# A change to a kernel

A Trainium2 kernel in raw Bass. Each change is traced through the code before it is run; then its result is given, and at the end why.

## The reference

~~~python
import numpy as np
import jax
import jax.numpy as jnp
def _softmax(x, axis=-1):
    return jax.nn.softmax(x, axis=axis)
def _gelu(x):
    return jax.nn.gelu(x, approximate=True)
def _silu(x):
    return jax.nn.silu(x)
def _sigmoid(x):
    return jax.nn.sigmoid(x)
def _layernorm(x, axis=-1, eps=1e-05):
    m = jnp.mean(x, axis=axis, keepdims=True)
    v = jnp.var(x, axis=axis, keepdims=True)
    return (x - m) / jnp.sqrt(v + eps)
def _scatter_add(tgt, idx, src, axis=0):
    return tgt.at[idx].add(src)
def _segment_sum(src, seg, n):
    return jax.ops.segment_sum(src, seg, n)
kernel_name = 'mk_hybrid_d1_jaxref_r4_621779'
def setup_inputs(seed: int=0):
    np.random.seed(seed)
    _w = jnp.asarray
    def _L0_attn_a_setup():
        import jax, jax.numpy as jnp
        import numpy as np
        NUM_HEADS = 16
        HIDDEN = 256
        HEAD_DIM = HIDDEN // NUM_HEADS
        GROUP_SIZE = 64
        def _attention(q, k, v, head_dim):
            scores = jnp.einsum('bghqd,bghkd->bghqk', q, k) / head_dim ** 0.5
            w = jax.nn.softmax(scores, axis=-1)
            return jnp.einsum('bghqk,bghkd->bghqd', w, v)
        key = jax.random.key(seed)
        k1, k2, k3 = jax.random.split(key, 3)
        hidden_states = jax.random.normal(k1, (2, 2048, HIDDEN), dtype=jnp.float32)
        w_qkv = jax.random.normal(k2, (3 * HIDDEN, HIDDEN), dtype=jnp.float32) * 0.02
        b_qkv = jax.random.normal(k3, (3 * HIDDEN,), dtype=jnp.float32) * 0.02
        return {'hidden_states': hidden_states, 'w_qkv': w_qkv, 'b_qkv': b_qkv}
    _L0_attn_a_in = _L0_attn_a_setup()
    def _L0_attn_b_setup():
        import jax, jax.numpy as jnp
        import numpy as np
        HIDDEN = 256
        HEADS = 16
        BATCH = 2
        SEQ = 512
        key = jax.random.key(seed)
        k1, k2, k3 = jax.random.split(key, 3)
        x = jax.random.normal(k1, (BATCH, SEQ, HIDDEN), dtype=jnp.float32)
        w_qkv = jax.random.normal(k2, (3 * HIDDEN, HIDDEN), dtype=jnp.float32)
        w_o = jax.random.normal(k3, (HIDDEN, HIDDEN), dtype=jnp.float32)
        return {'x': x, 'w_qkv': w_qkv, 'w_o': w_o}
    _L0_attn_b_in = _L0_attn_b_setup()
    def _L0_ffn_setup():
        import jax, jax.numpy as jnp
        import numpy as np
        key = jax.random.key(seed)
        k1, k2, k3, k4 = jax.random.split(key, 4)
        B, T, M = (4, 512, 256)
        E, F = (16, 1024)
        x = jax.random.normal(k1, (B, T, M), dtype=jnp.float32) * 0.02
        Wg = jax.random.normal(k2, (M, E), dtype=jnp.float32) * 0.02
        w1 = jax.random.normal(k3, (E, M, F), dtype=jnp.float32) * 0.02
        w2 = jax.random.normal(k4, (E, F, M), dtype=jnp.float32) * 0.02
        return {'x': x, 'Wg': Wg, 'w1': w1, 'w2': w2}
    _L0_ffn_in = _L0_ffn_setup()
    _d = {'L0_attn_a_hidden_states': _L0_attn_a_in['hidden_states'], 'L0_attn_a_w_qkv': _L0_attn_a_in['w_qkv'], 'L0_attn_a_b_qkv': _L0_attn_a_in['b_qkv'], 'L0_attn_b_w_qkv': _L0_attn_b_in['w_qkv'], 'L0_attn_b_w_o': _L0_attn_b_in['w_o'], 'L0_ffn_Wg': _L0_ffn_in['Wg'], 'L0_ffn_w1': _L0_ffn_in['w1'], 'L0_ffn_w2': _L0_ffn_in['w2']}
    _x0 = _d['L0_attn_a_hidden_states']
    _d['L0_attn_a_hidden_states'] = jax.random.normal(jax.random.fold_in(jax.random.key(seed), 1), (16, 1024, 256), dtype=_x0.dtype)
    del _x0
    return _d
def reference(L0_attn_a_hidden_states, L0_attn_a_w_qkv, L0_attn_a_b_qkv, L0_attn_b_w_qkv, L0_attn_b_w_o, L0_ffn_Wg, L0_ffn_w1, L0_ffn_w2):
    def _L0_attn_a_ref(hidden_states, w_qkv, b_qkv):
        import jax, jax.numpy as jnp
        import numpy as np
        NUM_HEADS = 16
        HIDDEN = 256
        HEAD_DIM = HIDDEN // NUM_HEADS
        GROUP_SIZE = 64
        def _attention(q, k, v, head_dim):
            scores = jnp.einsum('bghqd,bghkd->bghqk', q, k) / head_dim ** 0.5
            w = jax.nn.softmax(scores, axis=-1)
            return jnp.einsum('bghqk,bghkd->bghqd', w, v)
        b, n, _ = hidden_states.shape
        h, d, G = (NUM_HEADS, HEAD_DIM, GROUP_SIZE)
        ng = n // G
        half = G // 2
        qkv = hidden_states @ w_qkv.T + b_qkv
        qkv = qkv.reshape(b, n, 3, h, d).transpose(2, 0, 3, 1, 4)
        q, k, v = (qkv[0], qkv[1], qkv[2])
        def grp(x):
            return x.reshape(b, h, ng, G, d).transpose(0, 2, 1, 3, 4)
        q, k, v = (grp(q), grp(k), grp(v))
        q1, q2 = (q[:, :, :, :half], q[:, :, :, half:])
        k1, k2 = (k[:, :, :, :half], k[:, :, :, half:])
        v1, v2 = (v[:, :, :, :half], v[:, :, :, half:])
        q2 = jnp.roll(q2, -half, axis=2)
        k2 = jnp.roll(k2, -half, axis=2)
        v2 = jnp.roll(v2, -half, axis=2)
        out1 = _attention(q1, k1, v1, d)
        out2 = _attention(q2, k2, v2, d)
        out = jnp.concatenate([out1, out2], axis=3)
        out = jnp.concatenate([out[:, :, :, :half], jnp.roll(out[:, :, :, half:], half, axis=2)], axis=3)
        out = out.transpose(0, 2, 1, 3, 4).reshape(b, n, h * d)
        return out
    def _L0_attn_b_ref(x, w_qkv, w_o):
        import jax, jax.numpy as jnp
        import numpy as np
        HIDDEN = 256
        HEADS = 16
        BATCH = 2
        SEQ = 512
        b, s, hid = x.shape
        heads = HEADS
        d = hid // heads
        qkv = x @ w_qkv.T * hid ** (-0.5)
        qkv = qkv.reshape(b, s, 3, heads, d)
        q = jnp.transpose(qkv[:, :, 0], (0, 2, 1, 3))
        k = jnp.transpose(qkv[:, :, 1], (0, 2, 1, 3))
        v = jnp.transpose(qkv[:, :, 2], (0, 2, 1, 3))
        scores = jnp.einsum('bhqd,bhkd->bhqk', q, k) * d ** (-0.5)
        attn = jax.nn.softmax(scores, axis=-1) * (s / np.sqrt(s - 1.0))
        out = jnp.einsum('bhqk,bhkd->bhqd', attn, v) * s ** (-0.5)
        out = jnp.transpose(out, (0, 2, 1, 3)).reshape(b, s, hid)
        return out @ w_o.T * hid ** (-0.5)
    def _L0_ffn_ref(x, Wg, w1, w2):
        import jax, jax.numpy as jnp
        import numpy as np
        d = x.shape[-1]
        xr = x.reshape(-1, d)
        S = xr.shape[0]
        E = Wg.shape[1]
        C = (S + E - 1) // E
        gate = jax.nn.softmax(xr @ Wg, axis=-1)
        idx = jnp.argmax(gate, axis=1)
        gates_s = jnp.take_along_axis(gate, idx[:, None], axis=1)[:, 0]
        onehot = jax.nn.one_hot(idx, E, dtype=jnp.int32)
        loc = jnp.sum((jnp.cumsum(onehot, axis=0) - 1) * onehot, axis=1)
        valid = loc < C
        loc_pad = jnp.minimum(loc, C)
        dispatched = jnp.zeros((E, C + 1, d), dtype=x.dtype).at[idx, loc_pad].set(xr)
        dispatched = dispatched[:, :C]
        h = jax.nn.relu(jnp.einsum('ecm,emf->ecf', dispatched, w1))
        expert_out = jnp.einsum('ecf,efm->ecm', h, w2)
        gathered = expert_out[idx, jnp.minimum(loc, C - 1)]
        combined = gathered * (gates_s * valid.astype(x.dtype))[:, None]
        return combined.reshape(x.shape)
    x = L0_attn_a_hidden_states
    x = x + _L0_attn_a_ref(_layernorm(x, axis=-1), L0_attn_a_w_qkv, L0_attn_a_b_qkv)
    x = x + _L0_ffn_ref(_layernorm(x, axis=-1), L0_ffn_Wg, L0_ffn_w1, L0_ffn_w2)
    x = x + _L0_attn_b_ref(_layernorm(x, axis=-1), L0_attn_b_w_qkv, L0_attn_b_w_o)
    x = x + _L0_ffn_ref(_layernorm(x, axis=-1), L0_ffn_Wg, L0_ffn_w1, L0_ffn_w2)
    return x
_drawn_inputs = setup_inputs
def setup_inputs(seed=0):
    import zlib
    import numpy as np
    out = dict(_drawn_inputs(seed))
    spreads = {}
    factors = {}
    for name, (base, spread) in spreads.items():
        noise = np.random.default_rng([zlib.crc32(name.encode()), seed]).standard_normal(out[name].shape)
        drawn = base * np.exp(spread * noise) if base else spread * noise
        out[name] = jnp.asarray(drawn.astype(out[name].dtype))
    for name, factor in factors.items():
        out[name] = (out[name] * factor).astype(out[name].dtype)
    return out
~~~

## The kernel

This version passes the check below. Parts that the changes do not touch are left out, as marked.

~~~python
from contextlib import ExitStack
import concourse.bass as bass
from concourse import mybir
ALU = mybir.AluOpType
ACT = mybir.ActivationFunctionType
AX_X = mybir.AxisListType.X
F32 = mybir.dt.float32
F32R = mybir.dt.float32r
BF16 = mybir.dt.bfloat16
U32 = mybir.dt.uint32
EPS = 1e-5
def tools(nc, ctx, stage):
    own = []
    def sb(name, shape, dt):
        return ctx.enter_context(nc.sbuf_tensor(f"{stage}_{name}", shape, dt))
    def ps(name, shape):
        return ctx.enter_context(nc.psum_tensor(f"{stage}_{name}", shape, F32))
    def sem(name):
        own.append(nc.alloc_semaphore(f"{stage}_{name}"))
        return own[-1]
# ... lines 21 to 25 left out
def row(view, g):
    if isinstance(g, int):
        return view[g]
    letters = "a b c d e"[:2 * (len(view.shape) - 1) - 1]
    return view[bass.ds(g, 1)].rearrange(f"o {letters} -> (o {letters[0]}){letters[1:]}")
def after(eng, sem, value):
    if isinstance(value, int) and value <= 0:
        return
    eng.wait_ge(sem, value)
# ... lines 35 to 45 left out
    def __init__(self, eng, sem, per, before=0):
        self.eng, self.sem, self.per, self.before, self.n = eng, sem, per, before, 0
# ... lines 48 to 57 left out
    last = None
    products = [p for a_hi, a_lo, b_hi, b_lo in operands for p in ((a_hi, b_hi), (a_hi, b_lo), (a_lo, b_hi))]
    for n, (a, b) in enumerate(products):
        last = nc.tensor.matmul(out, a, b, start=start and n == 0, stop=stop and n == len(products) - 1, **kw)
    return last
class Shared:
    def __init__(self, nc, ctx):
        self.ident = ctx.enter_context(nc.sbuf_tensor("ident", [128, 128], F32))
# ... lines 66 to 77 left out
    def settle(self, eng):
        eng.sem_inc(self.settled, 1)
def window_attention_stage(nc, T, x, wT, bias, att):
    N, D = x.shape
    G = 512
    NG = N // G
    H, HD, W = 16, 16, 32
# ... lines 85 to 87 left out
    with ExitStack() as ctx:
        sb, ps, sem = tools(nc, ctx, "a")
        X = [sb(f"x{s}", [128, 4, D], F32) for s in range(2)]
# ... lines 91 to 101 left out
        OT = [sb(f"oT{s}", [128, 4, 128], F32) for s in range(2)]
        O = [sb(f"o{s}", [128, H, HD], F32) for s in range(2)]
# ... lines 104 to 109 left out
        rden = sb("rden", [128, H], F32)
# ... lines 111 to 119 left out
        psO = ps("psO", [128, 4, 128])
        psX = ps("psX", [128, 4, 4, 32])
        w_loaded, w_hi_ready, w_split, set_up = sem("w_loaded"), sem("w_hi_ready"), sem("w_split"), sem("set_up")
        x_loaded, att_stored = [sem("x_loaded0"), sem("x_loaded1")], [sem("att_stored0"), sem("att_stored1")]
# ... lines 124 to 128 left out
        pv_done, oT_ready, turned = sem("pv_done"), sem("oT_ready"), sem("turned")
        o_ready, o_used, dve_seq, pool_seq = sem("o_ready"), sem("o_used"), sem("dve_seq"), sem("pool_seq")
        first_keys_ready = sem("first_keys_ready")
        var_ready = sem("var_ready")
        mx_ready, rden_ready = sem("mx_ready"), sem("rden_ready")
# ... lines 134 to 394 left out
        def _(pe):
# ... lines 396 to 416 left out
            def scores(g, s, t):
# ... lines 418 to 423 left out
                for c in range(2):
                    for w in range(4):
                        tok = slice(128 * t + 32 * w, 128 * t + 32 * w + 32)
                        for r in range(2):
                            rows = slice(64 * r, 64 * r + 64)
# ... lines 429 to 431 left out
            def values(g, s, t):
                n = 4 * g + t
                if t == 0:
                    pe.wait_ge(proj_taken, 8 * g + 8)
                pe.wait_ge(pt_ready, 4 * n + 4)
                after(pe, oT_ready, n)
                for c in range(4):
                    for h in range(4):
                        last = nc.tensor.matmul(psO[32 * h:32 * h + 32, c, :], VA[s][:, t, 4 * c + h, :], PT[t % 2][:, 8 * (c % 2) + 4 * (c // 2) + h, :],
                                                start=True, stop=True)
                last.then_inc(pv_done, 1)
# ... lines 443 to 484 left out
def routing_stage(nc, T, R, stage, x, Wg, att=None, x_out=None):
    N, D = x.shape
    E, C, CH = R.E, R.C, R.columns
    TI = 8
    G = 128 * TI
# ... lines 490 to 495 left out
    XB = 3 if att is None else 2
# ... lines 497 to 499 left out
    with ExitStack() as ctx:
        sb, ps, sem = tools(nc, ctx, stage)
        X = [sb(f"x{r}", [128, TI, D], F32) for r in range(XB)]
# ... lines 503 to 539 left out
        rows = sb("rows", [128, 128], F32)
# ... lines 541 to 547 left out
        psE = ps("psE", [128, G // 4])
# ... lines 549 to 555 left out
        x_loaded = [sem(f"x_loaded{r}") for r in range(XB)]
# ... lines 557 to 590 left out
        def _(pool):
# ... lines 592 to 617 left out
            def entries(g):
# ... lines 619 to 621 left out
                for v in range(2):
                    nc.gpsimd.tensor_tensor(entry[s][:, :, v], onehot[s][:].unsqueeze(3).broadcast_to([128, TI, E, CE]),
                                            what[s][:, v].unsqueeze(2).broadcast_to([128, TI, E, CE]), ALU.mult).then_inc(entry_ready, 1)
# ... lines 625 to 630 left out
        def _(act):
            def normalise(q):
                act.wait_ge(shift_ready, q + 1)
                after(act, xT_done, q - 1)
                for t in range(TI):
                    last = nc.scalar.activation(XN[q % 2][:, t, :], XO[q % 3][:, t, :], ACT.Identity,
                                                bias=shift[q % 2][:, t:t + 1], scale=rstd[q % 2][:, t:t + 1])
                last.then_inc(xn_ready, 1)
            def take_transposed(q):
                act.wait_ge(xT_done, q + 1)
                after(act, by_expert_done, q - 1)
                nc.scalar.activation(xT[q % 2][:], psT[:], ACT.Copy).then_inc(xT_ready, 1)
            def take_by_expert(q):
                act.wait_ge(by_expert_done, q + 1)
                after(act, logits_done, q)
                nc.scalar.activation(logits_by_expert[:], psE[:], ACT.Copy).then_inc(by_expert_taken, 1)
# ... lines 647 to 657 left out
        def _(dve):
# ... lines 659 to 661 left out
            def add_attention(q):
                dve.wait_ge(x_loaded[q % XB], 16 * (q // XB + 1))
# ... lines 664 to 669 left out
            def measure(q, t):
                if t == 0:
# ... lines 672 to 674 left out
                    else:
                        dve.wait_ge(x_loaded[q % XB], 16 * (q // XB + 1))
# ... lines 677 to 683 left out
            def choose(g, ahead):
# ... lines 685 to 694 left out
                nc.vector.tensor_tensor(below[:].rearrange("p (j h) e -> p j h e", h=2), by_tile,
                                        halves(mx).unsqueeze(3).broadcast_to([128, TI // 2, 2, E]), ALU.subtract).then_inc(below_ready, 1)
# ... lines 697 to 718 left out
            def encode(g):
# ... lines 720 to 724 left out
                nc.vector.reciprocal(share[:], total[:]).then_inc(share_ready, 1)
# ... lines 726 to 739 left out
                nc.vector.tensor_tensor(what[s][:, 1], in_column[:], wide(share[:]), ALU.mult).then_inc(codes_ready, 1)
                after(dve, table_done, g - 1)
                nc.vector.tensor_tensor(in_row[s][:], rows[:].unsqueeze(1).broadcast_to([128, TI, 128]),
                                        place_row[:].unsqueeze(2).broadcast_to([128, TI, 128]), ALU.is_equal).then_inc(in_row_ready, 1)
# ... lines 744 to 819 left out
def expert_stage(nc, T, R, stage, x, w1, w2):
    N = x.shape[0]
    E, D, F = w1.shape
    C = R.C
    G = 512 if C % 1024 == 0 else C // 2
# ... lines 825 to 827 left out
    with ExitStack() as ctx:
        sb, ps, sem = tools(nc, ctx, stage)
# ... lines 830 to 847 left out
        Y = [sb(f"y{s}", [128, TI, D], F32) for s in range(2)]
        psT = ps("psT", [128, 2, 512])
        psH = [ps(f"psH{s}", [128, 512]) for s in range(2)]
        psE = [ps(f"psE{s}", [128, 4, D]) for s in range(2)]
# ... lines 852 to 859 left out
        def load_weights(sp, e):
            sp.dma_start(w1_raw[:], row(w1.rearrange("e (k p) f -> e p k f", p=128), e)).then_inc(w_loaded, 16)
            sp.dma_start(w2_raw[:], row(w2.rearrange("e (f p) d -> e p f d", p=128), e)).then_inc(w_loaded, 16)
        QUARTERS = [(w1_raw, w1_hi, w1_lo, 0), (w1_raw, w1_hi, w1_lo, 1), (w2_raw, w2_hi, w2_lo, 0), (w2_raw, w2_hi, w2_lo, 1)]
# ... lines 864 to 917 left out
        def _(act):
# ... lines 919 to 921 left out
            def split_x_hi(g, s):
                act.wait_ge(xT_done, g + 1)
                after(act, h_done, NF * (g - 1))
                nc.scalar.activation(xhi[s][:], psT[:, :, 0:G], ACT.Copy).then_inc(hi_ready, 1)
            def split_w_hi(s, e, c):
# ... lines 927 to 929 left out
                raw, hi, _, part = QUARTERS[c]
                nc.scalar.activation(quarter(hi[s], part), quarter(raw, part), ACT.Copy).then_inc(hi_written, 1)
# ... lines 932 to 950 left out
        def _(dve):
# ... lines 952 to 966 left out
            def normalise(g, q):
                dve.wait_ge(std_ready, g + 1)
                nc.vector.reciprocal(rstd[:], std[:]).then_inc(rstd_ready, 1)
                dve.wait_ge(rstd_ready, g + 1)
                after(dve, xT_done, g)
                for t in range(TI):
                    last = nc.vector.tensor_scalar(XN[:, t, :], XG[q][:, t, :], mv[:, t, 0:1], rstd[:, t:t + 1], ALU.subtract, ALU.mult)
                last.then_inc(xn_ready, 1)
# ... lines 975 to 977 left out
            def split_w_lo(s, e, c):
                dve.wait_ge(hi_written, 4 * e + c + 1)
                raw, hi, lo, part = QUARTERS[c]
# ... lines 981 to 1025 left out
            for t in range(TI):
# ... lines 1027 to 1030 left out
                nc.vector.scalar_tensor_tensor(out=Y[1][:, t, :], in0=psE[1][:, t, :], scalar=gate[q][:, t:t + 1],
                                               in1=XG[q][:, t, :], op0=ALU.mult, op1=ALU.add).then_inc(last_y_ready, 1)
# ... lines 1033 to 1075 left out
def projection_stage(nc, T, stage, x, wT, qk, v):
    N, D = x.shape
    G = 512
    NG = N // G
    H, HD = 16, 16
# ... lines 1081 to 1083 left out
    with ExitStack() as ctx:
        sb, ps, sem = tools(nc, ctx, stage)
        X = [sb(f"x{s}", [128, 4, D], F32) for s in range(2)]
# ... lines 1087 to 1103 left out
        x_loaded, qkv_stored = [sem(f"x_loaded{s}") for s in range(2)], [sem(f"qkv_stored{s}") for s in range(2)]
# ... lines 1105 to 1112 left out
        def _(sp):
            sp.dma_start(X[0][:], xg_[0, 0]).then_inc(x_loaded[0], 16)
            sp.dma_start(w_raw[:], wT.rearrange("(k p) n -> p k n", p=128)).then_inc(w_loaded, 16)
            sp.dma_start(X[1][:], xg_[1, 0]).then_inc(x_loaded[1], 16)
            def store_qkv(g, s, i):
                half = slice(G * s, G * s + G)
                sp.wait_ge(qk_lo_ready, 4 * g + 4)
                for part in range(2):
                    cs = slice(2 * part, 2 * part + 2)
                    for r, buf in ((2 * part, QKH), (2 * part + 1, QKL)):
                        sp.dma_start(row(qkb, i)[r, :, half].rearrange("(c p) n -> p c n", p=128), buf[s][:, cs, :].bitcast(F32)).then_inc(qkv_stored[s], 16)
                sp.wait_ge(v_ready, 2 * g + 2)
                sp.dma_start(row(vb[s], i), VA[s][:]).then_inc(qkv_stored[s], 16)
            def group(g, s, i):
                if next_is_there(g, 2):
                    sp.wait_ge(xn_ready, g + 1)
                    sp.dma_start(X[s][:], row(xg_[s], i + 1)).then_inc(x_loaded[s], 16)
# ... lines 1130 to 1136 left out
        def _(pool):
            for s in range(2):
                nc.gpsimd.memset(VA[s][:, :, :, HD:HD + 1], 1.0).then_inc(set_up, 1)
        @block.scalar
        def _(act):
# ... lines 1142 to 1145 left out
            def split_hi(g, s):
                act.wait_ge(xT_done, g + 1)
                after(act, v_done, 2 * g - 2)
                nc.scalar.activation(xhi[s][:], psT[:], ACT.Copy).then_inc(hi_ready, 1)
            deviation(0)
            act.wait_ge(w_loaded, 16)
            nc.scalar.activation(w_hi[:], w_raw[:], ACT.Copy).then_inc(w_hi_ready, 1)
            split_hi(0, 0)
            deviation(1)
            def group(g, s, i):
                after(act, qkv_stored[s], 80 * i)
                for c in range(4):
                    act.wait_ge(qk_done, 4 * g + c + 1)
                    nc.scalar.activation(QKH[s][:, c, :], psQ[c % 2][:], ACT.Copy, scale=D ** -0.5).then_inc(qk_hi_ready, 1)
                    if c == 2 and next_is_there(g):
                        split_hi(g + 1, 1 - s)
                for c in range(2):
                    act.wait_ge(v_done, 2 * g + c + 1)
                    nc.scalar.activation(VA[s][:, :, 2 * c:2 * c + 2, 0:HD].rearrange("p h t d -> p t h d"),
                                         psV[c][:].rearrange("p t (h d) -> p t h d", h=H), ACT.Copy, scale=D ** -0.5).then_inc(v_ready, 1)
# ... lines 1166 to 1169 left out
        def _(dve):
            def measure(g, s, i):
                dve.wait_ge(x_loaded[s], 16 * (i + 1))
# ... lines 1173 to 1182 left out
            def normalise(g, s):
                dve.wait_ge(std_ready, g + 1)
                nc.vector.reciprocal(rstd[:], std[:]).then_inc(rstd_ready, 1)
                dve.wait_ge(rstd_ready, g + 1)
                after(dve, xT_done, g - 1)
                for t in range(4):
                    last = nc.vector.tensor_scalar(XN[s][:, t, :], X[s][:, t, :], mv[:, t, 0:1], rstd[:, t:t + 1],
                                                   ALU.subtract, ALU.mult)
                last.then_inc(xn_ready, 1)
# ... lines 1192 to 1203 left out
            def group(g, s, i):
                for c in range(4):
                    dve.wait_ge(qk_hi_ready, 4 * g + c + 1)
                    nc.vector.scalar_tensor_tensor(out=QKL[s][:, c, :], in0=psQ[c % 2][:], scalar=D ** -0.5,
                                                   in1=QKH[s][:, c, :].bitcast(F32), op0=ALU.mult, op1=ALU.subtract).then_inc(qk_lo_ready, 1)
# ... lines 1209 to 1219 left out
        def _(pe):
            def transposes(g, s):
                pe.wait_ge(xn_ready, g + 1)
                after(pe, lo_ready, g)
                for t in range(4):
                    for k in range(2):
                        last = nc.tensor.transpose(psT[:, k, 128 * t:128 * t + 128], XN[s][:, t, 128 * k:128 * k + 128], T.ident[:])
# ... lines 1227 to 1229 left out
            def group(g, s, i):
# ... lines 1231 to 1237 left out
                for c in range(2):
                    after(pe, v_ready, 2 * g + c - 1)
                    for t in range(2):
                        tok = slice(256 * c + 128 * t, 256 * c + 128 * t + 128)
                        last = three_pass(nc, psV[c][:, t, :], [(xhi[s][:, k, tok], xlo[s][:, k, tok], w_hi[:, k, 2 * D:], w_lo[:, k, 2 * D:])
# ... lines 1243 to 1249 stand in the diff
    H, HD = 16, 16
    PB = H // 2
    NP = B * PB
    KC = S // 128
    QROW, MROW = 48, 50
    NG = 21
    OUT_SCALE = S / float(S - 1) ** 0.5 * S ** -0.5 * D ** -0.5
    xb = x.rearrange("(b p q c) d -> b c q p d", q=4, c=2, p=128)
# ... lines 1258 to 1263 stand in the diff
        K = [sb(f"k{j}", [128, S], F32R) for j in range(4)]
        V = [sb(f"v{j}", [128, 2, 2, KC // 2, HD + 1], F32) for j in range(4)]
        P = sb("p", [128, 4 * KC, 512], F32)
        best = [sb(f"best{s}", [128, 2, 2, KC], F32) for s in range(2)]
        mx = [sb(f"mx{s}", [128, 2 * KC], F32) for s in range(2)]
        nm = [sb(f"nm{s}", [2 * KC, 128], F32) for s in range(2)]
# ... lines 1270 to 1277 stand in the diff
        X = [sb(f"x{n}", [128, D], F32) for n in range(PB)]
        Y = [sb(f"y{n}", [128, D], F32) for n in range(PB)]
        w_raw = sb("w_raw", [128, 2, D], F32)
        w_hi = sb("w_hi", [128, 2, D], F32R)
        w_lo = sb("w_lo", [128, 2, D], F32R)
        psM = [ps(f"psM{s}", [128, 2, 512]) for s in range(2)]
        psE = ps("psE", [128, 3, 512])
        psO = ps("psO", [128, 512])
        w_loaded, w_hi_ready, w_ready = sem("w_loaded"), sem("w_hi_ready"), sem("w_ready")
        ones_ready = [sem(f"ones_ready{a}") for a in range(2)]
        end_hi_ready, end_lo_ready, end_y_ready = sem("end_hi_ready"), sem("end_lo_ready"), sem("end_y_ready")
        qk_loaded = [sem(f"qk_loaded{j}") for j in range(4)]
        v_loaded = [sem(f"v_loaded{j}") for j in range(4)]
        max_loaded = [sem(f"max_loaded{j}") for j in range(4)]
        x_loaded = [sem(f"x_loaded{n}") for n in range(PB)]
        y_stored = [sem(f"y_stored{n}") for n in range(PB)]
# ... lines 1294 to 1308 stand in the diff
            return isinstance(p, int) and p <= 0
        def batches(pair):
            for b in range(B):
                for pb in range(PB):
                    pair(b * PB + pb, pb, b)
        def ahead(pp, pb, i):
            return (pp + 1, (pb + 1) % 4, i + LEAD) if i < KC - LEAD else (pp + 2, (pb + 2) % 4, i + LEAD - KC)
        def turn_of(pp, pb, b, n):
            return b * 2 + (pb + n) // 4
        def turned_unit(pp, pb):
            return pp - 4, (pb + 4) % 8 // 4, pb % 4
        def out_unit(pp, pb, b):
            return pp - 9, (b - 1, pb - 1) if pb > 0 else (b - 2, PB - 1)
        def has_turned(pp):
            return not (isinstance(pp, int) and pp < 4)
        def has_out(pp):
            return not (isinstance(pp, int) and pp < 9)
        def load_queries(eng, pp, j):
            for a in range(2):
                r = 64 * a
                eng.dma_start(Q[j][r:r + 32, :].bitcast(F32), row(qkp, pp)[a, 0:2]).then_inc(qk_loaded[j], 16)
                eng.dma_start(Q[j][r + 32:r + 48, :].bitcast(F32), row(qkp, pp)[a, 0]).then_inc(qk_loaded[j], 16)
        def load_keys(eng, pp, j):
            for a in range(2):
# ... lines 1333 to 1335 left out
                eng.dma_start(K[j][r:r + 16, :].bitcast(F32), row(qkp, pp)[a, 2]).then_inc(qk_loaded[j], 16)
                eng.dma_start(K[j][r + 16:r + 48, :].bitcast(F32), row(qkp, pp)[a, 2:4]).then_inc(qk_loaded[j], 16)
        def load_values(eng, pp, j):
            eng.dma_start(V[j][:].rearrange("p s x k w -> p s (x k w)"), vp[pp % PB, pp // PB]).then_inc(v_loaded[j], 16)
        @block.sync
        def _(sp):
# ... lines 1342 to 1345 left out
            def load_max(pp, j):
                sp.wait_ge(nm_lo_ready, pp + 1)
                for a in range(2):
                    r = 64 * a + QROW
                    sp.dma_start(Q[j][r:r + 1, :].bitcast(F32), nm_hi[j % 2][KC * a:KC * a + KC, :].bitcast(F32)).then_inc(max_loaded[j], 16)
                    sp.dma_start(Q[j][r + 1:r + 2, :].bitcast(F32), nm_lo[j % 2][KC * a:KC * a + KC, :].bitcast(F32)).then_inc(max_loaded[j], 16)
            def load_x(b, n):
                sp.dma_start(X[n][:], row(xb, b)[n // 4, n % 4]).then_inc(x_loaded[n], 16)
            def store_out(u, b, n):
                if u <= NP - 9:
                    sp.wait_ge(y_ready, u + 1)
                else:
                    sp.wait_ge(end_y_ready, n + 1)
                T.settle(sp)
# ... lines 1360 to 1365 stand in the diff
            sp.dma_start(w_raw[:], woT.rearrange("(k p) n -> p k n", p=128)).then_inc(w_loaded, 16)
            load_max(0, 0)
            for n in range(PB):
                load_x(0, n)
            def pair(pp, pb, b):
                if there(pp + 3):
                    after(sp, e_done, pp * NG)
                    T.settle(sp)
# ... lines 1374 to 1385 stand in the diff
            for n in range(PB):
                sp.wait_ge(y_stored[n], 16 * B)
        @block.gpsimd
        def _(pool):
            for j in range(4):
                nc.gpsimd.memset(K[j][96:128, :].bitcast(F32), 1.0).then_inc(ones_ready[1], 1)
            def split_max(p, j, turn_before):
                s = j % 2
                pool.wait_ge(nm_ready, p + 1)
                after(pool, max_loaded[(j + 2) % 4], turn_before * 64)
                T.settle(pool)
                nc.gpsimd.tensor_copy(nm_hi[s][:], nm[s][:]).then_inc(nm_hi_ready, 1)
                pool.wait_ge(nm_hi_ready, p + 1)
# ... lines 1399 to 1405 stand in the diff
                nc.gpsimd.tensor_copy(oT_hi[:, k, span], oT[slot][:]).then_inc(xo_hi_ready, 1)
                pool.wait_ge(xo_hi_ready, u + 1)
                T.settle(pool)
                nc.gpsimd.tensor_tensor(oT_lo[:, k, span], oT[slot][:], oT_hi[:, k, span].bitcast(F32), ALU.subtract).then_inc(xo_lo_ready, 1)
            def add_x(u, b, n):
                pool.wait_ge(x_loaded[n], 16 * b + 16)
                T.settle(pool)
                pool.wait_ge(y_scaled, u + 1)
                T.settle(pool)
                nc.gpsimd.tensor_tensor(Y[n][:], Y[n][:], X[n][:], ALU.add).then_inc(y_ready, 1)
# ... lines 1416 to 1428 left out
        def _(act):
# ... lines 1430 to 1434 left out
            nc.scalar.activation(w_hi[:], w_raw[:], ACT.Copy).then_inc(w_hi_ready, 1)
            def take_max(p, j):
                act.wait_ge(mT_done, p + 1)
                after(act, nm_lo_ready, p - 1)
                nc.scalar.activation(nm[j % 2][:], psE[0:2 * KC, 2, 0:128], ACT.Copy, scale=-1.0).then_inc(nm_ready, 1)
            def exps(pp, g):
                u, n = GROUPS[g]
                act.wait_ge(e_done, NG * pp + g + 1)
                if (u + n - 1) % 4 < n:
                    after(act, pv_done, KC * (pp - 1) + (u + n - 1) // 4 + 1)
                src = psE[:, 0:2, :] if n == 2 else psE[:, 2:3, :]
# ... lines 1446 to 1457 stand in the diff
                nc.scalar.activation(Y[n][:], bank[:, 0:256], ACT.Copy, scale=OUT_SCALE).then_inc(y_scaled, 1)
            take_max(0, 0)
            def pair(pp, pb, b):
                for g in range(NG):
                    if g == VALUES_AT and not first(pp):
                        take_values(pp - 1)
                    if g == OUT_AT and has_out(pp):
                        u, (ub, n) = out_unit(pp, pb, b)
# ... lines 1466 to 1481 stand in the diff
                dve.wait_ge(m_done, 16 * mp + 2 * qt + h + 1)
                nc.vector.reduce_max(best[j % 2][:, h, :, qt], psM[h][:], AX_X).then_inc(m_taken, 1)
                if qt == KC - 1 and h == 1:
                    dve.wait_ge(m_taken, 16 * mp + 16)
# ... lines 1486 to 1500 stand in the diff
            for m in range(2 * (KC + LEAD)):
                maximum(m // 16, m // 16, m % 16 // 2, m % 2)
            dve.wait_ge(w_hi_ready, 1)
            nc.vector.tensor_tensor(w_lo[:], w_raw[:], w_hi[:].bitcast(F32), ALU.subtract).then_inc(w_ready, 1)
            def pair(pp, pb, b):
                for i in range(KC):
                    mp, j, qt = ahead(pp, pb, i)
# ... lines 1508 to 1521 stand in the diff
                dve.wait_ge(x_loaded[n], 16 * B)
                dve.wait_ge(y_stored[n], 16 * (B - 1))
                nc.vector.scalar_tensor_tensor(out=Y[n][:], in0=psE[:, (n + 1) % 3, 0:256], scalar=OUT_SCALE, in1=X[n][:],
                                               op0=ALU.mult, op1=ALU.add).then_inc(end_y_ready, 1)
        @block.tensor
        def _(pe):
            def scores_by_query(mp, j, turn, qt, h, lead=0):
                if qt == 0 and h == 0:
                    pe.wait_ge(qk_loaded[j], (turn + 1) * 128)
                after(pe, m_taken, 16 * mp + 2 * qt + h - 1)
                for a in (lead, 1 - lead):
                    r = slice(64 * a, 64 * a + QROW)
                    last = nc.tensor.matmul(psM[h][:, a, :], Q[j][r, 128 * qt:128 * qt + 128], K[j][r, 512 * h:512 * h + 512],
                                            start=True, stop=True)
                last.then_inc(m_done, 1)
            def max_rows(p, j):
                pe.wait_ge(mx_ready, p + 1)
                nc.tensor.transpose(psE[0:2 * KC, 2, 0:128], mx[j % 2][:], T.ident[:]).then_inc(mT_done, 1)
            def scores_by_key(pp, j, turn, g):
# ... lines 1541 to 1544 left out
                for u in range(u0, u0 + n):
                    kc, half, a = u // 4, u // 2 % 2, u % 2
                    r = slice(64 * a, 64 * a + MROW)
                    last = nc.tensor.matmul(psE[:, u - u0 if n == 2 else 2, :], K[j][r, 128 * kc:128 * kc + 128],
                                            Q[j][r, 512 * half:512 * half + 512], start=True, stop=True)
                last.then_inc(e_done, 1)
# ... lines 1551 to 1557 stand in the diff
                        last = nc.tensor.matmul(psO[32 * q:32 * q + HD + 1, 256 * a:256 * a + 256], V[j][:, kc // 4, a, kc % 4, :],
                                                P[:, 4 * kc + 2 * (q // 2) + a, 256 * (q % 2):256 * (q % 2) + 256],
# ... lines 1560 to 1575 stand in the diff
                if b == B - 1:
                    pe.wait_ge(xo_lo_ready, PB * b + 4)
                    pe.wait_ge(end_lo_ready, n // 2 + 1)
                else:
                    pe.wait_ge(xo_lo_ready, PB * b + 5 + n // 2)
                tok = slice(128 * n, 128 * n + 128)
                three_pass(nc, bank[:, 0:256], [(oT_hi[:, k, tok], oT_lo[:, k, tok], w_hi[:, k, :], w_lo[:, k, :])
                                                for k in range(2)]).then_inc(wo_done, 1)
            for m in range(2 * (KC + LEAD)):
# ... lines 1585 to 1589 left out
            def pair(pp, pb, b):
                def query(m, g):
                    mp, mj, qt = ahead(pp, pb, m // 2)
                    if there(mp):
                        scores_by_query(mp, mj, turn_of(pp, pb, b, 1 if m // 2 < KC - LEAD else 2), qt, m % 2,
                                        (GROUPS[g][0] + GROUPS[g][1]) % 2)
                def key(g):
                    if g == OUT_AT and has_out(pp):
# ... lines 1598 to 1605 stand in the diff
                        values(pp - 1, (pb - 1) % 4, kc, heads)
                def output():
                    if has_out(pp):
# ... lines 1609 to 1643 stand in the diff
                after(pe, end_y_ready, n - 2)
                project_out(B - 1, n, psE[:, (n + 1) % 3, :])
def hybrid_kernel(nc, x, wqkv_aT, bqkv_a, wqkv_bT, woT, wg, w1, w2, out):
    N, D = x.shape
    H, S = 16, 1024
    NH = N // S * H
# ... lines 1650 to 1655 stand in the diff
        R = Router(nc, ctx, N)
        window_attention_stage(nc, T, x, wqkv_aT, bqkv_a, att)
# ... lines 1658 to 1664 stand in the diff
           L0_ffn_w1, L0_ffn_w2):
    import numpy as np
    import concourse.bacc as bacc
    from concourse.bass_utils import run_bass_kernel_spmd
    shape = L0_attn_a_hidden_states.shape
    arrays = {
# ... lines 1671 to 1674 left out
        "woT": np.ascontiguousarray(np.asarray(L0_attn_b_w_o).T),
# ... lines 1676 to 1685 left out
~~~

## The check

Each version is built for the chip and then run in the instruction-level simulator with its race detector on. The run must end, and the outputs must be finite and agree with the reference within bounds. A version can fail by a data race, a semaphore race, a deadlock, NaN or inf, wrong values, a read of memory that it has not written, or a refusal by the build. The simulator fills memory that was never written with NaN and refuses most reads of bytes that still belong to an earlier tile.

## Change 1, to the kernel above

~~~diff
--- before.py
+++ after.py
@@ -1243,7 +1243,7 @@
                                                                 for k in range(2)])
                     last.then_inc(v_done, 1)
             groups(pe, NG, group)
-def attention_stage(nc, T, stage, x, qk, v, woT, out):
+def attention_stage(nc, T, stage, x, qk, v, ot, woT, out):
     N, D = x.shape
     S = 1024
     B = N // S
@@ -1258,6 +1258,7 @@
     ob = out.rearrange("(b q c p) d -> b c q p d", q=4, c=2, p=128)
     qkp = qk.rearrange("r (u x) d n -> u x r d n", x=2)
     vp = v.rearrange("b p s (u x) k w -> u b p s (x k w)", x=2)
+    rows = ot.rearrange("(b k i) a (m w) c -> b k m (i a) w c", k=2, i=4, m=4)
     with ExitStack() as ctx:
         sb, ps, sem = tools(nc, ctx, stage)
         Q = [sb(f"q{j}", [128, S], F32R) for j in range(4)]
@@ -1270,8 +1271,10 @@
         nm_hi = [sb(f"nm_hi{s}", [2 * KC, 128], F32R) for s in range(2)]
         nm_lo = [sb(f"nm_lo{s}", [2 * KC, 128], F32R) for s in range(2)]
         OT = sb("oT", [128, 512], F32)
-        rden = sb("rden", [128, 2, KC], F32)
-        O = sb("o", [128, KC, D], F32)
+        raw = [sb(f"raw{s}", [128, 256], F32) for s in range(2)]
+        den = [sb(f"den{s}", [128, 256], F32) for s in range(2)]
+        end_raw = sb("end_raw", [128, S], F32)
+        end_den = sb("end_den", [128, S], F32)
         oT = [sb(f"ofT{s}", [128, 256], F32) for s in range(2)]
         oT_hi = sb("oT_hi", [128, 2, S], F32R)
         oT_lo = sb("oT_lo", [128, 2, S], F32R)
@@ -1294,15 +1297,18 @@
         m_done, m_taken, mx_ready, mT_done = sem("m_done"), sem("m_taken"), sem("mx_ready"), sem("mT_done")
         nm_ready, nm_hi_ready, nm_lo_ready = sem("nm_ready"), sem("nm_hi_ready"), sem("nm_lo_ready")
         e_done, p_ready, pv_done = sem("e_done"), sem("p_ready"), sem("pv_done")
-        oT_ready, t_done, o_ready, rden_ready = sem("oT_ready"), sem("t_done"), sem("o_ready"), sem("rden_ready")
-        xo_done, xo_taken, xo_hi_ready, xo_lo_ready = sem("xo_done"), sem("xo_taken"), sem("xo_hi_ready"), sem("xo_lo_ready")
+        oT_ready, oT_stored, rden_ready, ofT_ready = sem("oT_ready"), sem("oT_stored"), sem("rden_ready"), sem("ofT_ready")
+        unit_loaded = [sem(f"unit_loaded{s}") for s in range(2)]
+        end_loaded = [sem(f"end_loaded{m}") for m in range(4)]
+        end_rden_ready, end_oT_ready = sem("end_rden_ready"), sem("end_oT_ready")
+        xo_hi_ready, xo_lo_ready = sem("xo_hi_ready"), sem("xo_lo_ready")
         values_clear = sem("values_clear")
         wo_done, y_scaled, y_ready = sem("wo_done"), sem("y_scaled"), sem("y_ready")
         block = ctx.enter_context(nc.Block())
         GROUPS = [(3 * g // 2, 2) if g % 2 == 0 else ((3 * g + 1) // 2, 1) for g in range(NG)]
         HOLDS = [next(g for g in range(NG) if GROUPS[g][0] + GROUPS[g][1] > u) for u in range(4 * KC)]
         LEAD = 5
-        OUT_AT, MAX_AT, VALUES_AT, NORM_AT = 1, 11, 3, 3
+        OUT_AT, MAX_AT, VALUES_AT, INVERT_AT = 1, 13, 3, 10
         def there(p, end=NP):
             return not (isinstance(p, int) and p >= end)
         def first(p):
@@ -1360,6 +1366,17 @@
                 sp.dma_start(row(ob, b)[n // 4, n % 4], Y[n][:]).then_inc(y_stored[n], 16)
                 if there(b + 1, B):
                     load_x(b + 1, n)
+            def store_values(p):
+                sp.wait_ge(oT_ready, p + 1)
+                T.settle(sp)
+                sp.dma_start(ot[p].rearrange("a r c -> r a c"), OT[:].rearrange("r (a c) -> r a c", a=2)).then_inc(oT_stored, 16)
+            def load_unit(u, slot, b, k, m, needed):
+                sp.wait_ge(oT_stored, 16 * needed)
+                T.settle(sp)
+                after(sp, ofT_ready, u - 1)
+                T.settle(sp)
+                sp.dma_start(raw[slot][:], rows[b, k, m][:, 0:HD, :]).then_inc(unit_loaded[slot], 16)
+                sp.dma_start(den[slot][:], rows[b, k, m][:, HD:HD + 1, :].broadcast_to([8, HD, 256])).then_inc(unit_loaded[slot], 16)
             load_queries(sp, 0, 0)
             load_queries(sp, 1, 1)
             load_pair(2, 2)
@@ -1374,12 +1391,23 @@
                     after(sp, pv_done, pp * KC)
                     T.settle(sp)
                     load_pair(pp + 3, (pb + 3) % 4)
+                if not first(pp):
+                    store_values(pp - 1)
+                if has_turned(pp):
+                    u, k, m = turned_unit(pp, pb)
+                    load_unit(u, pb % 2, b if pb >= 4 else b - 1, k, m, PB * b + 4 if pb >= 4 else PB * b)
                 if there(pp + 1):
                     load_max(pp + 1, (pb + 1) % 4)
                 if has_out(pp):
                     u, (ub, n) = out_unit(pp, pb, b)
                     store_out(u, ub, n)
             batches(pair)
+            store_values(NP - 1)
+            sp.wait_ge(oT_stored, 16 * NP)
+            for m in range(4):
+                span = slice(256 * m, 256 * m + 256)
+                sp.dma_start(end_den[:, span], rows[B - 1, 1, m][:, HD:HD + 1, :].broadcast_to([8, HD, 256])).then_inc(end_loaded[m], 16)
+                sp.dma_start(end_raw[:, span], rows[B - 1, 1, m][:, 0:HD, :]).then_inc(end_loaded[m], 16)
             store_out(NP - 9, B - 2, PB - 1)
             for n in range(PB):
                 store_out(PB * B - PB + n, B - 1, n)
@@ -1399,7 +1427,12 @@
                 nc.gpsimd.tensor_tensor(nm_lo[s][:], nm[s][:], nm_hi[s][:].bitcast(F32), ALU.subtract).then_inc(nm_lo_ready, 1)
             def split_out(u, slot, k, m, b):
                 span = slice(256 * m, 256 * m + 256)
-                pool.wait_ge(xo_taken, u + 1)
+                pool.wait_ge(rden_ready, u + 1)
+                T.settle(pool)
+                after(pool, xo_lo_ready, u - 1)
+                T.settle(pool)
+                nc.gpsimd.tensor_tensor(oT[slot][:], raw[slot][:], den[slot][:], ALU.mult).then_inc(ofT_ready, 1)
+                pool.wait_ge(ofT_ready, u + 1)
                 T.settle(pool)
                 after(pool, wo_done, PB * (b - 1) + 2 * m + 2)
                 T.settle(pool)
@@ -1446,12 +1479,8 @@
                 nc.scalar.activation(P[:, u:u + n, :], src, ACT.Exp, scale=HD ** -0.5).then_inc(p_ready, 1)
             def take_values(p):
                 act.wait_ge(pv_done, KC * p + KC)
-                after(act, t_done, p)
+                after(act, oT_stored, 16 * p)
                 nc.scalar.activation(OT[:], psO[:], ACT.Copy).then_inc(oT_ready, 1)
-            def take_out(u, slot, bank):
-                act.wait_ge(xo_done, u + 1)
-                after(act, xo_lo_ready, u - 1)
-                nc.scalar.activation(oT[slot][:], bank[:, 128:384], ACT.Copy).then_inc(xo_taken, 1)
             def scale_y(u, b, n, bank):
                 act.wait_ge(wo_done, u + 1)
                 after(act, y_stored[n], 16 * b)
@@ -1466,16 +1495,14 @@
                         scale_y(u, ub, n, psE[:, 2, :])
                     if g == MAX_AT and there(pp + 1):
                         take_max(pp + 1, (pb + 1) % 4)
-                    if g == MAX_AT and has_turned(pp):
-                        take_out(pp - 4, pb % 2, psE[:, 2, :])
                     exps(pp, g)
             batches(pair)
             take_values(NP - 1)
             scale_y(NP - 9, B - 2, PB - 1, psE[:, 0, :])
             act.wait_ge(wo_done, PB * (B - 1))
             for m in range(4):
-                act.wait_ge(xo_done, NP - 3 + m)
-                nc.scalar.activation(oT_hi[:, 1, 256 * m:256 * m + 256], psM[m // 2][:, m % 2, 128:384], ACT.Copy).then_inc(end_hi_ready, 1)
+                act.wait_ge(end_oT_ready, m + 1)
+                nc.scalar.activation(oT_hi[:, 1, 256 * m:256 * m + 256], end_raw[:, 256 * m:256 * m + 256], ACT.Copy).then_inc(end_hi_ready, 1)
         @block.vector
         def _(dve):
             def maximum(mp, j, qt, h):
@@ -1486,15 +1513,15 @@
                     after(dve, mT_done, mp - 1)
                     nc.vector.tensor_tensor(mx[j % 2][:], best[j % 2][:, 0].rearrange("p a q -> p (a q)"),
                                             best[j % 2][:, 1].rearrange("p a q -> p (a q)"), ALU.max).then_inc(mx_ready, 1)
-            def normalise(p, pb, b):
-                dve.wait_ge(t_done, p + 1)
-                tv = psO[:].rearrange("p (a t w) -> p a t w", a=2, t=KC)
-                nc.vector.reciprocal(rden[:], tv[:, :, :, HD]).then_inc(rden_ready, 1)
-                dve.wait_ge(rden_ready, p + 1)
-                if pb % 4 == 0:
-                    after(dve, xo_taken, PB * b + pb - 4)
-                nc.vector.tensor_tensor(O[:, :, 32 * pb:32 * pb + 32].rearrange("p t (a d) -> p a t d", a=2), tv[:, :, :, 0:HD],
-                                        rden[:].unsqueeze(3).broadcast_to([128, 2, KC, HD]), ALU.mult).then_inc(o_ready, 1)
+            def invert(u, slot):
+                dve.wait_ge(unit_loaded[slot], 32 * (u // 2 + 1))
+                nc.vector.reciprocal(den[slot][:], den[slot][:]).then_inc(rden_ready, 1)
+            def divide_end(m):
+                span = slice(256 * m, 256 * m + 256)
+                dve.wait_ge(end_loaded[m], 32)
+                nc.vector.reciprocal(end_den[:, span], end_den[:, span]).then_inc(end_rden_ready, 1)
+                dve.wait_ge(end_rden_ready, m + 1)
+                nc.vector.tensor_tensor(end_raw[:, span], end_raw[:, span], end_den[:, span], ALU.mult).then_inc(end_oT_ready, 1)
             for j in range(4):
                 nc.vector.memset(K[j][32:64, :].bitcast(F32), 1.0).then_inc(ones_ready[0], 1)
             nc.vector.memset(psO[:], 0.0).then_inc(values_clear, 1)
@@ -1508,14 +1535,16 @@
                     for h in range(2):
                         if there(mp):
                             maximum(mp, j, qt, h)
-                        if 2 * i + h == NORM_AT and not first(pp):
-                            normalise(pp - 1, (pb - 1) % PB, b if pb > 0 else b - 1)
+                        if 2 * i + h == INVERT_AT and has_turned(pp):
+                            invert(pp - 4, pb % 2)
             batches(pair)
-            normalise(NP - 1, PB - 1, B - 1)
+            divide_end(0)
             for m in range(4):
+                if m < 3:
+                    divide_end(m + 1)
                 span = slice(256 * m, 256 * m + 256)
                 dve.wait_ge(end_hi_ready, m + 1)
-                nc.vector.tensor_tensor(oT_lo[:, 1, span], psM[m // 2][:, m % 2, 128:384], oT_hi[:, 1, span].bitcast(F32),
+                nc.vector.tensor_tensor(oT_lo[:, 1, span], end_raw[:, span], oT_hi[:, 1, span].bitcast(F32),
                                         ALU.subtract).then_inc(end_lo_ready, 1)
             for n in range(PB):
                 dve.wait_ge(wo_done, PB * (B - 1) + n + 1)
@@ -1551,7 +1580,7 @@
             def values(pp, j, kc, heads=(0, 1)):
                 pe.wait_ge(p_ready, NG * pp + HOLDS[4 * kc + 2 + heads[-1]] + 1)
                 if kc == 0 and heads[0] == 0:
-                    after(pe, o_ready, pp)
+                    after(pe, oT_ready, pp)
                     pe.wait_ge(v_loaded[j], 16 * (pp // 4) + 16)
                 for a in heads:
                     for q in range(4):
@@ -1560,16 +1589,6 @@
                                                 start=kc == 0 and a == 0, stop=kc == KC - 1, skip_group_check=True)
                 if heads[-1] == 1:
                     last.then_inc(pv_done, 1)
-            def turn_values(p):
-                pe.wait_ge(oT_ready, p + 1)
-                for c in range(4):
-                    last = nc.tensor.transpose(psO[:, 128 * c:128 * c + 128], OT[:, 128 * c:128 * c + 128], T.ident[:])
-                last.then_inc(t_done, 1)
-            def turn_out(k, m, needed, bank):
-                pe.wait_ge(o_ready, needed)
-                for t in range(2):
-                    last = nc.tensor.transpose(bank[:, 128 + 128 * t:256 + 128 * t], O[:, 2 * m + t, 128 * k:128 * k + 128], T.ident[:])
-                last.then_inc(xo_done, 1)
             def project_out(b, n, bank):
                 if b == 0 and n == 0:
                     pe.wait_ge(w_ready, 1)
@@ -1598,8 +1617,6 @@
                         pe.wait_ge(y_scaled, pp - 8)
                     if g == MAX_AT and there(pp + 1):
                         pe.wait_ge(nm_ready, pp + 2)
-                    if g == MAX_AT and has_turned(pp):
-                        pe.wait_ge(xo_taken, pp - 3)
                     scores_by_key(pp, pb % 4, turn_of(pp, pb, b, 0), g)
                 def last_values(kc, heads=(0, 1)):
                     if not first(pp):
@@ -1609,35 +1626,26 @@
                         pe.wait_ge(p_ready, NG * pp - 1)
                         u, (ub, n) = out_unit(pp, pb, b)
                         project_out(ub, n, psE[:, 2, :])
-                def turns():
+                def next_max_rows():
                     pe.wait_ge(p_ready, NG * pp + MAX_AT - 1)
-                    if has_turned(pp):
-                        u, k, m = turned_unit(pp, pb)
-                        turn_out(k, m, PB * b + 4 if pb >= 4 else PB * b, psE[:, 2, :])
                     if there(pp + 1):
                         max_rows(pp + 1, (pb + 1) % 4)
-                output(), query(0, -1), key(0), last_values(6)
-                query(1, 0), query(2, 0), key(1), key(2), last_values(7)
-                key(3), query(3, 3), key(4)
-                if not first(pp):
-                    turn_values(pp - 1)
-                key(5), query(4, 5), query(5, 5), key(6), values(pp, pb % 4, 0)
-                key(7), query(6, 7), key(8), values(pp, pb % 4, 1)
-                key(9), query(7, 9), key(10), query(8, 10), turns(), values(pp, pb % 4, 2, (0,))
-                query(9, 10), key(11), key(12), values(pp, pb % 4, 2, (1,))
-                values(pp, pb % 4, 3, (0,)), query(10, 12), key(13), query(11, 13), key(14), values(pp, pb % 4, 3, (1,))
+                output(), query(0, -1), key(0), query(1, 0), last_values(6)
+                query(2, 0), key(1), key(2), last_values(7)
+                key(3), query(3, 3), query(4, 3), key(4), values(pp, pb % 4, 0)
+                key(5), key(6), query(5, 6), values(pp, pb % 4, 1, (0,))
+                key(7), query(6, 7), key(8), values(pp, pb % 4, 1, (1,))
+                query(7, 8), key(9), query(8, 9), key(10), values(pp, pb % 4, 2)
+                key(11), query(9, 11), key(12), query(10, 12), next_max_rows(), values(pp, pb % 4, 3, (0,))
+                query(11, 12), key(13), key(14), values(pp, pb % 4, 3, (1,))
                 values(pp, pb % 4, 4, (0,)), key(15), query(12, 15), key(16), values(pp, pb % 4, 4, (1,))
-                key(17), query(13, 17), query(14, 17), key(18), key(19), values(pp, pb % 4, 5)
+                key(17), query(13, 17), key(18), query(14, 18), key(19), values(pp, pb % 4, 5)
                 key(20), query(15, 20)
             batches(pair)
             for kc in range(6, KC):
                 values(NP - 1, (NP - 1) % 4, kc)
             pe.wait_ge(p_ready, NG * NP)
             project_out(B - 2, PB - 1, psE[:, 0, :])
-            turn_values(NP - 1)
-            pe.wait_ge(m_taken, 16 * NP)
-            for m in range(4):
-                turn_out(1, m, NP, psM[m // 2][:, m % 2, :])
             for n in range(PB):
                 if n == 2:
                     pe.wait_ge(y_scaled, NP - 8)
@@ -1650,6 +1658,7 @@
     def scratch(name, shape, dt=F32):
         return nc.dram_tensor(f"scratch_{name}", shape, dt, kind="Internal").ap()
     att, x1 = scratch("att", [N // S, 2, S, D // 2]), scratch("x1", [N, D])
+    ot = scratch("ot", [NH // 2, 2, 128, 256])
     qk, v = scratch("qk", [4, NH, 16, S]), scratch("v", [N // S, 128, 2, H, 4, 17])
     with ExitStack() as ctx:
         T = Shared(nc, ctx)
@@ -1658,7 +1667,7 @@
         routing_stage(nc, T, R, "r1", x, wg, att, x1)
         expert_stage(nc, T, R, "e1", x1, w1, w2)
         projection_stage(nc, T, "cp", x1, wqkv_bT, qk, v)
-        attention_stage(nc, T, "at", x1, qk, v, woT, out)
+        attention_stage(nc, T, "at", x1, qk, v, ot, woT, out)
         routing_stage(nc, T, R, "r2", out, wg)
         expert_stage(nc, T, R, "e2", out, w1, w2)
 def kernel(L0_attn_a_hidden_states, L0_attn_a_w_qkv, L0_attn_a_b_qkv, L0_attn_b_w_qkv, L0_attn_b_w_o, L0_ffn_Wg,
~~~

### Trace

1. Diff hunks in order.
- Signature: gains `ot`, a DRAM scratch; `rows` is a 6-D view of it.
- SBUF: `rden` and `O` go; `raw`, `den` (two slots each), `end_raw` and `end_den` come.
- Semaphores: `t_done`, `o_ready`, `xo_done`, `xo_taken` go; `oT_stored`, `ofT_ready`, `unit_loaded`, `end_loaded`, `end_rden_ready`, `end_oT_ready` come. MAX_AT goes from 11 to 13; INVERT_AT is 10.
- SP: `store_values`, `load_unit` and the tail loads of `end_den`/`end_raw`.
- Pool: `split_out` multiplies `raw` by `den` into `oT[slot]`.
- ACT: `take_values` waits on `oT_stored`; `take_out` goes; the tail copies `end_raw`.
- DVE: `normalise` becomes `invert`; the tail becomes `divide_end`.
- PE: both turns go; the pair order is rewritten.
- `hybrid_kernel`: allocates `ot` [NH // 2, 2, 128, 256] and passes it.

2. Shapes. N = 16384, S = 1024, so B = 16, NH = 256, NP = 128. `ot` is [128, 2, 128, 256]. `rows` has b = 16, k = 2, i = 4, a = 2, m = 4, w = 32, c = 256. The i step is twice the a step, so (i a) merges into 8. `rows[b,k,m][:, 0:HD, :]` is [8, 16, 256], 128 × 256 elements for `raw[slot]`. The denominator is row HD = 16, broadcast over 16 rows on the source side; the Trainium skill allows a DMA source to repeat.

3. Partition meaning. `psO[32q+d, 256a+c]` holds head a, feature d, query column 256q+c, because P's unit is `4 * kc + 2 * (q // 2) + a` and its columns start at `256 * (q % 2)`. `store_values` puts that at `ot[p][a, 32q+d, c]`. Loading gives partition 16(2i+a)+d = 32i+16a+d, the hidden index within half k. The old `O[:, :, 32 * pb:...]` with (a d) gives the same. The hidden axis closes.

4. Does the column axis also agree? In the old path, `turn_values` transposes OT's block c' (128 columns): row p is OT column 128c'+p, and free position is 128c'+32q+w. The view `"p (a t w)"` reads that as a = c'//2 and t = 4(c'%2)+q. With h = c'%2, `O[p, t]` with t = 4h+q is query 256q+128h+p. `turn_out` moves `O[:, 2 * m + t, ...]` to column block 2m+t of `oT_hi`. The old column block n therefore held h = n//4, q = n%4.

5. In the new path `rows[b, k, m]` splits the 128 rows as (m w) with w = 32, so m is q. `raw` column c is 128h+p. `split_out` still writes `span = slice(256 * m, 256 * m + 256)`. Column block n of `oT_hi` and `oT_lo` now holds q = n//2, h = n%2.

6. Does the consumer follow? `project_out` keeps `tok = slice(128 * n, 128 * n + 128)`. `load_x` keeps `row(xb, b)[n // 4, n % 4]`, and `store_out` keeps `row(ob, b)[n // 4, n % 4]`, both indexed [c, q]. So n = 1 takes residual X and writes output for h = 0, q = 1, positions 256..383, while `oT` block 1 holds q = 0, h = 1, positions 128..255. Trips: n = 0 gives (0,0) on both sides; n = 1 differs; n = 4 reads block q = 2, h = 0 but stores h = 1, q = 0; n = 7 gives q = 3, h = 1 on both. Six of the eight blocks receive another token's attention output.

7. Might the hidden projection layout compensate? The query order in `qk` and the lines of `projection_stage` are unchanged, and the old chain of step 4 reached correct output with block n = 4h+q against the same `xb` and `ob`. Only the block order inside `oT_hi` moved. The tail has the same fault: `end_raw` span m comes from `rows[B - 1, 1, m]`. Nothing printed undoes the permutation.

8. Is the error large? V entries are near unit size, softmax over 1024 keys yields outputs of some hundredths, and OUT_SCALE after `w_o` keeps that scale. The query-dependent part is of the same order, so six blocks per batch are off by several hundredths, and the second routing can pick other experts. The exact bounds are not printed.

9. Does a race come first? OT: ACT waits `oT_stored` 16p before overwriting, so at most one store is in flight on that semaphore, and a full 16 means landed. `raw`/`den`: unit u=2 waits `ofT_ready` 1, which says unit 0 was multiplied; u = 1 uses the other slot. `unit_loaded[slot]` 32(u//2+1): unit 2 waits 64, both DMAs of unit 0 having landed. DVE rewrites `den` in place, then Pool waits `rden_ready` u+1.

10. DRAM order: pp = 4 loads b = 0, k = 0, m = 0 after `oT_stored` 64, pairs 0..3. pp = 8 takes b-1 = 0, k = 1 and needs 8 pairs. pp = 127 is u = 123, k = 0, m = 3, needed 124. The tail waits 16·128. Each `end_loaded[m]` is its own semaphore, and 32 means both loads.

11. psE bank 2: `next_max_rows` waits `p_ready` NG*pp+12, so exp g = 11, the last bank-2 reader, is done. key(13) waits `nm_ready` pp+2, which follows ACT's copy. psO: values kc = 0 waits `oT_ready` pp, so the copy out has finished.

12. Deadlock. kc = 0 needs unit 3, group 2, issued before key(4); kc = 2 needs unit 11, group 7; kc = 3 first head needs unit 14, group 9; kc = 5 needs unit 23, group 15; all are issued earlier. `take_values` at g = 3 needs last_values(7), issued before key(3). `max_rows` needs `mx_ready`, complete after DVE slot 5, ahead of invert at slot 10. Pool's call order is left out, so the order of `split_max` and `split_out` is unseen. The tail chain end_oT, end_hi, end_lo is acyclic.

13. Space: 12288 new bytes against 8256 removed; the stage's printed buffers come near 161 KB, well below the usable size before the unseen shared buffers. Pool touches SBUF only, DVE reads SBUF only, and every row loaded was written by a store.

14. Weighing: no ordering fault shows in the printed lines, while the block permutation is certain on every schedule. The forecast is finite but wrong output. The residual doubt is a loose bound.

Verdict before the run: it gives wrong values (chance of passing: 5 in 100).

### Result

The version gave wrong values.

~~~text
output 0 (16, 1024, 256): relative error 1.765e-01 (under 2e-2 is asked for); farthest at (0, 762, 164): 2.255824089050293 for -1.5067259073257446
~~~

## Trying a fix

Steps 5 and 6 found this. Token 762 is 256·2 + 128·1 + 122, so q = 2, h = 1, stored by n = 6, whose `oT` block now holds q = 3, h = 0. The same index in `load_x` and `store_out` must follow the new block order.

~~~diff
--- before.py
+++ after.py
@@ -1357,5 +1357,5 @@
                     sp.dma_start(Q[j][r + 1:r + 2, :].bitcast(F32), nm_lo[j % 2][KC * a:KC * a + KC, :].bitcast(F32)).then_inc(max_loaded[j], 16)
             def load_x(b, n):
-                sp.dma_start(X[n][:], row(xb, b)[n // 4, n % 4]).then_inc(x_loaded[n], 16)
+                sp.dma_start(X[n][:], row(xb, b)[n % 2, n // 2]).then_inc(x_loaded[n], 16)
             def store_out(u, b, n):
                 if u <= NP - 9:
@@ -1364,5 +1364,5 @@
                     sp.wait_ge(end_y_ready, n + 1)
                 T.settle(sp)
-                sp.dma_start(row(ob, b)[n // 4, n % 4], Y[n][:]).then_inc(y_stored[n], 16)
+                sp.dma_start(row(ob, b)[n % 2, n // 2], Y[n][:]).then_inc(y_stored[n], 16)
                 if there(b + 1, B):
                     load_x(b + 1, n)
~~~

Block n holds q = n // 2 and h = n % 2, and both views are indexed [c, q] with c = h, so residual, projection and stored rows now name the same tokens. The eight values of n still cover each block once, and shapes, counts and semaphores stay as they were, the tail included. The failing run ended with finite output and no race reported. A second wrong value behind the permutation is the remaining risk. Chance of passing: 93 in 100.

The patched version passed the check.

The pass confirms that residual, projection and store now name the same tokens, in the main loop and in the tail; the patched version was not run on a chip. The patch cures the fault with no added wait, and gives up neither an overlap nor any part of the change. Its two hunks were tested only together. Mending `tok` in `project_out` instead would also mean changing its waits `PB * b + 5 + n // 2` and `n // 2 + 1`, which rely on block n lying in unit m = n // 2.

## Why change 1 failed

The deciding rule comes from the code: one block index n must name the same tokens in `load_x`, in the `tok` columns of `oT_hi`/`oT_lo`, and in `store_out`. Before the change, `turn_values`, the view `"p (a t w) -> p a t w"` and `turn_out` kept the `oT` columns in the order that the `n // 4, n % 4` index expects.

A chip would compute the same wrong sums (not run there).

The trace in hindsight. The forecast was right. Steps 4 to 6 decided it; the block map and the count of six recompute exactly. Step 8 is false at the reported element: it says "off by several hundredths", where the message shows a gap of 3.7625. The printed code does not pin how the error grows to that size; step 8 was a guess about magnitude. Step 13's "DVE reads SBUF only" is true of the DVE instructions that the change adds or rewrites, not of the whole stage: `reduce_max` still reads `psM`, and the closing `scalar_tensor_tensor` reads `psE`. The counts of steps 10 and 13 recompute: 12288 bytes added, 8256 removed, 64 at `load_unit` of pair 4, 124 pairs for u = 123. Step 12 left Pool's call order open and step 13 the shared buffers; the patched version keeps both as they were and passes, which settles them for the check. The runs showed no second fault.

To carry over. When an on-chip transpose is replaced by a round trip through DRAM views, write out which token each block index n holds, and compare it with every load and store that still uses n.
